# Four-deep buffer ring for the final combine phase: buffers, semaphores, loads and stores on the sync queue, and the vector loop

A Trainium2 kernel in raw Bass, reviewed for correctness before it was run.

## The reference

~~~python
import numpy as np
import jax
import jax.numpy as jnp
def _softmax(x, axis=-1):
    return jax.nn.softmax(x, axis=axis)
def _gelu(x):
    return jax.nn.gelu(x, approximate=True)
def _silu(x):
    return jax.nn.silu(x)
def _sigmoid(x):
    return jax.nn.sigmoid(x)
def _layernorm(x, axis=-1, eps=1e-05):
    m = jnp.mean(x, axis=axis, keepdims=True)
    v = jnp.var(x, axis=axis, keepdims=True)
    return (x - m) / jnp.sqrt(v + eps)
def _scatter_add(tgt, idx, src, axis=0):
    return tgt.at[idx].add(src)
def _segment_sum(src, seg, n):
    return jax.ops.segment_sum(src, seg, n)
kernel_name = 'mk_adj_ffn_d1_adj_r2_6b087c'
def setup_inputs(seed: int=0):
    np.random.seed(seed)
    _w = jnp.asarray
    def _rec_inputs():
        import jax
        import jax.numpy as jnp
        _gk = jax.random.key(seed)
        x = 7.22e-05 + 1 * jax.random.normal(jax.random.fold_in(_gk, 1), (128, 64, 256), jnp.float32)
        _w = (1.0 + jnp.arange(64, dtype=jnp.float32)) ** (-0.5)
        _w = _w / _w.mean()
        _pij = jnp.clip(0.0625 * _w[:, None] * _w[None, :], 0.0, 1.0)
        _a = jax.random.uniform(jax.random.fold_in(_gk, 2), (128, 64, 64)) < _pij
        _a = jnp.logical_or(_a, jnp.swapaxes(_a, -1, -2))
        _a = jnp.logical_or(_a, jnp.eye(64, dtype=bool))
        _af = _a.astype(jnp.float32)
        _af = _af * jax.random.uniform(jax.random.fold_in(_gk, 3), (128, 64, 64), jnp.float32, 0.05, 1)
        adj = _af
        return (x, adj)
    x, adj = _rec_inputs()
    def _L0_gnn_setup():
        import jax, jax.numpy as jnp
        import numpy as np
        EMBED_DIM = 256
        NUM_HEADS = 8
        HEAD_DIM = EMBED_DIM // NUM_HEADS
        SCALE = HEAD_DIM ** (-0.5)
        B, S = (16, 512)
        key = jax.random.key(seed)
        ks = jax.random.split(key, 12)
        init = lambda k, shape: jax.random.normal(k, shape, dtype=jnp.float32) * EMBED_DIM ** (-0.5)
        return {'x': jax.random.normal(ks[0], (B, S, EMBED_DIM), dtype=jnp.float32), 'adj_matrix': jax.random.uniform(ks[1], (B, S, S), dtype=jnp.float32), 'bond_matrix': jax.random.uniform(ks[2], (B, S, S), dtype=jnp.float32), 'Wq': init(ks[3], (EMBED_DIM, EMBED_DIM)), 'bq': jnp.zeros((EMBED_DIM,), jnp.float32), 'Wk': init(ks[4], (EMBED_DIM, EMBED_DIM)), 'bk': jnp.zeros((EMBED_DIM,), jnp.float32), 'Wv': init(ks[5], (EMBED_DIM, EMBED_DIM)), 'bv': jnp.zeros((EMBED_DIM,), jnp.float32), 'Wo': init(ks[6], (EMBED_DIM, EMBED_DIM)), 'bo': jnp.zeros((EMBED_DIM,), jnp.float32), 'seq_len': S}
    _L0_gnn_all = _L0_gnn_setup()
    _L0_gnn_in = {k: v for k, v in _L0_gnn_all.items() if k in ('Wq', 'bq', 'Wk', 'bk', 'Wv', 'bv', 'Wo', 'bo')}
    del _L0_gnn_all
    def _L0_ffn_setup():
        import jax, jax.numpy as jnp
        import numpy as np
        EPS = 1e-05
        TOP_K = 2
        def _moe_forward(x, Wg, W1, b1, W2, b2, gamma, beta):
            B, S, D = x.shape
            xf = x.reshape(-1, D)
            logits = xf @ Wg
            topv, topi = jax.lax.top_k(logits, TOP_K)
            gate_w = jax.nn.softmax(topv, axis=-1)
            h = jax.nn.relu(jnp.einsum('td,edh->teh', xf, W1) + b1[None])
            y = jnp.einsum('teh,ehd->ted', h, W2) + b2[None]
            mu = jnp.mean(y, axis=-1, keepdims=True)
            var = jnp.mean((y - mu) ** 2, axis=-1, keepdims=True)
            y = (y - mu) / jnp.sqrt(var + EPS) * gamma[None] + beta[None]
            y_sel = jnp.take_along_axis(y, topi[:, :, None], axis=1)
            out = jnp.sum(gate_w[:, :, None] * y_sel, axis=1)
            return out.reshape(B, S, D)
        key = jax.random.key(seed)
        ks = jax.random.split(key, 8)
        B, S, D, H, E = (4, 1024, 256, 256, 8)
        sd = lambda fan_in: 1.0 / np.sqrt(fan_in)
        x = jax.random.normal(ks[0], (B, S, D), dtype=jnp.float32)
        Wg = jax.random.uniform(ks[1], (D, E), jnp.float32, -sd(D), sd(D))
        W1 = jax.random.uniform(ks[2], (E, D, H), jnp.float32, -sd(D), sd(D))
        b1 = jax.random.uniform(ks[3], (E, H), jnp.float32, -sd(D), sd(D))
        W2 = jax.random.uniform(ks[4], (E, H, D), jnp.float32, -sd(H), sd(H))
        b2 = jax.random.uniform(ks[5], (E, D), jnp.float32, -sd(H), sd(H))
        gamma = jnp.ones((E, D), jnp.float32)
        beta = jnp.zeros((E, D), jnp.float32)
        return {'x': x, 'Wg': Wg, 'W1': W1, 'b1': b1, 'W2': W2, 'b2': b2, 'gamma': gamma, 'beta': beta}
    _L0_ffn_all = _L0_ffn_setup()
    _L0_ffn_in = {k: v for k, v in _L0_ffn_all.items() if k in ('Wg', 'W1', 'b1', 'W2', 'b2', 'gamma', 'beta')}
    del _L0_ffn_all
    return {'x': x, 'adj': adj, 'L0_gnn_Wq': _L0_gnn_in['Wq'], 'L0_gnn_bq': _L0_gnn_in['bq'], 'L0_gnn_Wk': _L0_gnn_in['Wk'], 'L0_gnn_bk': _L0_gnn_in['bk'], 'L0_gnn_Wv': _L0_gnn_in['Wv'], 'L0_gnn_bv': _L0_gnn_in['bv'], 'L0_gnn_Wo': _L0_gnn_in['Wo'], 'L0_gnn_bo': _L0_gnn_in['bo'], 'L0_ffn_Wg': _L0_ffn_in['Wg'], 'L0_ffn_W1': _L0_ffn_in['W1'], 'L0_ffn_b1': _L0_ffn_in['b1'], 'L0_ffn_W2': _L0_ffn_in['W2'], 'L0_ffn_b2': _L0_ffn_in['b2'], 'L0_ffn_gamma': _L0_ffn_in['gamma'], 'L0_ffn_beta': _L0_ffn_in['beta']}
def reference(x, adj, L0_gnn_Wq, L0_gnn_bq, L0_gnn_Wk, L0_gnn_bk, L0_gnn_Wv, L0_gnn_bv, L0_gnn_Wo, L0_gnn_bo, L0_ffn_Wg, L0_ffn_W1, L0_ffn_b1, L0_ffn_W2, L0_ffn_b2, L0_ffn_gamma, L0_ffn_beta):
    import jax
    import jax.numpy as jnp
    def _L0_gnn_ref(x, adj_matrix, bond_matrix, Wq, bq, Wk, bk, Wv, bv, Wo, bo, seq_len):
        import jax, jax.numpy as jnp
        import numpy as np
        EMBED_DIM = 256
        NUM_HEADS = 8
        HEAD_DIM = EMBED_DIM // NUM_HEADS
        SCALE = HEAD_DIM ** (-0.5)
        B, S = (16, 512)
        b = x.shape[0]
        def proj(W, bias):
            y = jnp.einsum('bse,fe->bsf', x, W) + bias
            return y.reshape(b, seq_len, NUM_HEADS, HEAD_DIM).transpose(0, 2, 1, 3)
        q, k, v = (proj(Wq, bq), proj(Wk, bk), proj(Wv, bv))
        scores = jnp.einsum('bhqd,bhkd->bhqk', q, k) * SCALE
        mask = (adj_matrix + bond_matrix)[:, None, :, :]
        scores = scores * mask
        attn = jax.nn.softmax(scores, axis=-1)
        ctx = jnp.einsum('bhqk,bhkd->bhqd', attn, v)
        ctx = ctx.transpose(0, 2, 1, 3).reshape(b, seq_len, EMBED_DIM)
        return jnp.einsum('bse,fe->bsf', ctx, Wo) + bo
    def _L0_ffn_ref(x, Wg, W1, b1, W2, b2, gamma, beta):
        import jax, jax.numpy as jnp
        import numpy as np
        EPS = 1e-05
        TOP_K = 2
        def _moe_forward(x, Wg, W1, b1, W2, b2, gamma, beta):
            B, S, D = x.shape
            xf = x.reshape(-1, D)
            logits = xf @ Wg
            topv, topi = jax.lax.top_k(logits, TOP_K)
            gate_w = jax.nn.softmax(topv, axis=-1)
            h = jax.nn.relu(jnp.einsum('td,edh->teh', xf, W1) + b1[None])
            y = jnp.einsum('teh,ehd->ted', h, W2) + b2[None]
            mu = jnp.mean(y, axis=-1, keepdims=True)
            var = jnp.mean((y - mu) ** 2, axis=-1, keepdims=True)
            y = (y - mu) / jnp.sqrt(var + EPS) * gamma[None] + beta[None]
            y_sel = jnp.take_along_axis(y, topi[:, :, None], axis=1)
            out = jnp.sum(gate_w[:, :, None] * y_sel, axis=1)
            return out.reshape(B, S, D)
        return _moe_forward(x, Wg, W1, b1, W2, b2, gamma, beta)
    x = x + _L0_gnn_ref(_layernorm(x, axis=-1), adj, adj, L0_gnn_Wq, L0_gnn_bq, L0_gnn_Wk, L0_gnn_bk, L0_gnn_Wv, L0_gnn_bv, L0_gnn_Wo, L0_gnn_bo, 64)
    x = x + _L0_ffn_ref(_layernorm(x, axis=-1), L0_ffn_Wg, L0_ffn_W1, L0_ffn_b1, L0_ffn_W2, L0_ffn_b2, L0_ffn_gamma, L0_ffn_beta)
    return x
_drawn_inputs = setup_inputs
def setup_inputs(seed=0):
    import zlib
    import numpy as np
    out = dict(_drawn_inputs(seed))
    spreads = {'L0_gnn_bq': (0.0, 0.1),
     'L0_gnn_bk': (0.0, 0.1),
     'L0_gnn_bv': (0.0, 0.1),
     'L0_gnn_bo': (0.0, 0.1),
     'L0_ffn_gamma': (1.0, 0.2),
     'L0_ffn_beta': (0.0, 0.1)}
    factors = {}
    for name, (base, spread) in spreads.items():
        noise = np.random.default_rng([zlib.crc32(name.encode()), seed]).standard_normal(out[name].shape)
        drawn = base * np.exp(spread * noise) if base else spread * noise
        out[name] = jnp.asarray(drawn.astype(out[name].dtype))
    for name, factor in factors.items():
        out[name] = (out[name] * factor).astype(out[name].dtype)
    return out
~~~

## The kernel before

This version passed the check below.

Parts that the change does not touch are left out, as marked.

~~~python
import concourse.bass as bass
from concourse import mybir
from contextlib import ExitStack
def gnn_moe_kernel(nc, x, adj, Wq, bq, Wk, bk, Wv, bv, Wo, bo, Wg, W1, b1, W2, b2, gamma, beta, out):
    F32 = mybir.dt.float32
    BF16 = mybir.dt.bfloat16
    I32 = mybir.dt.int32
    U32 = mybir.dt.uint32
    ALU = mybir.AluOpType
    ACT = mybir.ActivationFunctionType
    AX = mybir.AxisListType.X
    ds = bass.ds
    P = 128
    B, S, D = x.shape
    E, _, HID = W1.shape
    T = B * S
    TILES = T // P
    PAIRS = TILES // 2
    KC = D // P
    HEADS = 8
    HD = D // HEADS
    HPC = P // HD
    SCALE = float(HD) ** -0.5
    EPS = 1e-5
    TOPK = 2
    BLK = 256
    BH = BLK // P
    CAP = T + BLK
    IDLE = E * CAP
    ROWS = IDLE + BLK
    NB = TOPK * T // BLK + E
    ROW = D + 1
    NOWHERE = TOPK * T
    RB = 4
    ROUTE = 9
    PLACE = 4
    TABLE_STEPS = 15
# ... lines 38 to 40 left out
    rows_dram = nc.dram_tensor("expert_rows", (ROWS, ROW), F32).ap()
    y_dram = nc.dram_tensor("expert_out", (TOPK * T, D), F32).ap()
    y_tiles = y_dram.rearrange("(s t p) d -> p s t d", s=TOPK, p=P)
    ctx = ExitStack()
    with ctx:
        def sb(name, shape, dt=F32):
            return ctx.enter_context(nc.sbuf_tensor(name, shape, dt))
        def sem(name):
            return ctx.enter_context(nc.semaphore(name))
# ... lines 50 to 86 left out
        pr = [sb(f"pr{j}", [P, HEADS, S]) for j in range(2)]
        mx = sb("mx", [P, 2, HEADS])
        sums = sb("sums", [P, 2, HEADS])
        rsum = sb("rsum", [P, 2, HEADS])
        pT = [sb(f"pT{j}", [P, HEADS // 2, P]) for j in range(2)]
        cT = [sb(f"cT{j}", [P, KC, P]) for j in range(2)]
        h2T = sb("h2T", [P, KC, 2 * P])
        lgT = sb("lgT", [E, 2 * P])
        lg = sb("lg", [P, 2, E])
        top8 = sb("top8", [P, 2, 8])
        top = sb("top", [P, TILES * TOPK])
        topi = sb("topi", [P, 2, 8], U32)
        topf = sb("topf", [P, 2, TOPK])
        hot = sb("hot", [P, 2, TOPK, E])
        cnt = sb("cnt", [P, 2, E], BF16)
        cum = sb("cum", [P, 3, E], BF16)
        place = sb("place", [P, 2, E])
        picked = sb("picked", [P, 2, TOPK, E])
        posf = sb("posf", [P, 2, TOPK])
        pos = [sb(f"pos{i}", [P, 2, TOPK], U32) for i in range(2)]
        rw = [sb(f"rw{i}", [P, 2, TOPK, ROW]) for i in range(2)]
        gd = sb("gd", [P, TILES])
        ge = sb("ge", [P, TILES])
        gates = sb("gates", [P, TILES, TOPK])
        tot = sb("tot", [1, E])
        first_pad = sb("first_pad", [1, E + 1], I32)
        nblk_i = sb("nblk_i", [1, E], I32)
        nblk = sb("nblk", [1, E])
        zero8 = sb("zero8", [1, E])
        ends = sb("ends", [1, E])
        blk_no = sb("blk_no", [1, NB])
        past = sb("past", [1, NB, E])
        past_n = sb("past_n", [1, NB, E])
        exp_f = sb("exp_f", [1, NB])
        skip = sb("skip", [1, NB])
        start_f = sb("start_f", [1, NB])
        start_t = sb("start_t", [1, NB], I32)
        exp_t = sb("exp_t", [1, NB], I32)
        pad = sb("pad", [P, BH, ROW])
        dst = [sb(f"dst{i}", [P, BH], U32) for i in range(RB)]
        xg = [sb(f"xg{i}", [P, BH, ROW]) for i in range(RB)]
        w1 = [sb(f"w1_{i}", [P, KC, HID]) for i in range(2)]
        xgT, h1T, yb, yo = ([ad[:, (2 * n + i) * 2 * D:(2 * n + i + 1) * 2 * D].rearrange("p (a d) -> p a d", a=2)
                             for i in range(2)] for n in range(4))
        stat3 = [sb(f"stat3_{i}", [P, BH, 6]) for i in range(2)]
        mv3 = [sb(f"mv3_{i}", [P, BH, 2]) for i in range(2)]
        ve3 = sb("ve3", [P, BH])
        rstd3 = [sb(f"rstd3_{i}", [P, BH]) for i in range(2)]
        wn = [w1[0], w1[1]] + [g[:, :, :].rearrange("p a c -> p (a c)")[:, 0:KC * D].rearrange("p (c e) -> p c e", c=KC)
                               for g in xg[0:2]]
        bank = [ctx.enter_context(nc.psum_tensor(f"bank{i}", [P, 512], F32)) for i in range(8)]
        bT, bQ, bK, bV, bS0, bS1, bP0, bP1 = bank
        bS = [bS0, bS1]
        bP = [bP0, bP1]
        LT = 2 * P
        RK = LT + 2 * E
        weights_in = sem("weights_in")
        moe_in = sem("moe_in")
        w_natural = sem("w_natural")
        w_turned = sem("w_turned")
        w_ready = sem("w_ready")
        consts = sem("consts")
        pool_steps = sem("pool_steps")
        consts_all = sem("consts_all")
        x_in = [sem(f"x_in{i}") for i in range(2)]
        ln1_stats = sem("ln1_stats")
        ln1_var = sem("ln1_var")
        ln1_eps = sem("ln1_eps")
        ln1_rstd = sem("ln1_rstd")
        h_ready = sem("h_ready")
        h_turned = sem("h_turned")
        hT_ready = sem("hT_ready")
        q_done = sem("q_done")
        k_done = sem("k_done")
        v_done = sem("v_done")
        qT_ready = sem("qT_ready")
        kd_ready = sem("kd_ready")
        v_ready = sem("v_ready")
        v_swapped = [sem(f"v_swapped{i}") for i in range(2)]
        scores_done = sem("scores_done")
        masked = sem("masked")
        row_max = sem("row_max")
        shifted = sem("shifted")
        exp_done = sem("exp_done")
        row_sum = sem("row_sum")
        row_rsum = sem("row_rsum")
        probs_ready = sem("probs_ready")
        probs_turned = sem("probs_turned")
        pT_ready = sem("pT_ready")
        ctx_done = sem("ctx_done")
        cT_ready = sem("cT_ready")
        o_done = sem("o_done")
        xb_ready = sem("xb_ready")
        res_ready = sem("res_ready")
        ln2_stats = sem("ln2_stats")
        ln2_var = sem("ln2_var")
        ln2_eps = sem("ln2_eps")
        ln2_rstd = sem("ln2_rstd")
        rows_ready = sem("rows_ready")
        h2_turned = sem("h2_turned")
        h2T_ready = sem("h2T_ready")
        lgT_done = sem("lgT_done")
        lgT_ready = sem("lgT_ready")
        lg_done = sem("lg_done")
        top_kept = sem("top_kept")
        pick0 = sem("pick0")
        route = sem("route")
        cnt_ready = sem("cnt_ready")
        rank_done = sem("rank_done")
        place_steps = sem("place_steps")
        pos_ready = sem("pos_ready")
        dst_ready = sem("dst_ready")
        rows_out = [sem(f"rows_out{i}") for i in range(2)]
        table = sem("table")
        total_done = sem("total_done")
        gate_exp = sem("gate_exp")
        gates_steps = sem("gates_steps")
        pads_out = sem("pads_out")
        xg_in = [sem(f"xg_in{i}") for i in range(RB)]
        w1_in = [sem(f"w1_in{i}") for i in range(2)]
        xg_turned = sem("xg_turned")
        xgT_ready = sem("xgT_ready")
        dst_kept = sem("dst_kept")
        h1_done = sem("h1_done")
        h1T_ready = sem("h1T_ready")
        y_done = sem("y_done")
        yb_ready = sem("yb_ready")
        ln3_stats = sem("ln3_stats")
        ln3_var = sem("ln3_var")
        ln3_eps = sem("ln3_eps")
        ln3_rstd = sem("ln3_rstd")
        y_norm = sem("y_norm")
        y_scaled = sem("y_scaled")
        yo_ready = sem("yo_ready")
        y_out = [sem(f"y_out{i}") for i in range(RB)]
        yc_in = [sem(f"yc_in{i}") for i in range(2)]
        added0 = sem("added0")
        added1 = sem("added1")
        out_done = sem("out_done")
        def pairs(eng, body):
            body(0, 0, 0, True, False)
            with eng.Fori(0, (PAIRS - 2) // 2) as i:
                body(i * 2 + 1, i, 1, False, False)
                body(i * 2 + 2, i + 1, 0, False, False)
            body(PAIRS - 1, (PAIRS - 1) // 2, (PAIRS - 1) % 2, False, True)
        def blocks(eng, body):
            for i in range(RB):
                body(i, 0, i)
            with eng.Fori(1, NB // RB - 1) as q:
                for r in range(RB):
                    body(q * RB + r, q, r)
            for i in range(NB - RB, NB):
                body(i, NB // RB - 1, i % RB)
        passed = {}
        def wait_apart(eng, signal, value):
            if eng.engine not in passed:
                passed[eng.engine] = sem(f"passed_{len(passed)}")
            eng.wait_ge(signal, value)
            eng.sem_inc(passed[eng.engine], 1)
        block = ctx.enter_context(nc.Block())
        @block.sync
        def _(sp):
            def load_pair(p, half, par):
                if not (isinstance(p, int) and p < 2):
                    sp.wait_ge(x_in[par], half * 32)
                sp.dma_start(xr[:, ds(p * (2 * D), 2 * D)].rearrange("p (t d) -> p t d", d=D),
                             xt[:, ds(p * 2, 2), :]).then_inc(x_in[par], 16)
                sp.dma_start(ad[:, ds(p * (2 * S), 2 * S)].rearrange("p (t k) -> p t k", k=S),
                             adjt[:, ds(p * 2, 2), :]).then_inc(x_in[par], 16)
            load_pair(0, 0, 0)
            for i, w in enumerate((Wq, Wk, Wv, Wo)):
                sp.dma_start(wn[i][:, :, :], w.rearrange("(c p) e -> p c e", p=P)).then_inc(w_natural, 16)
            load_pair(1, 0, 1)
            def swap_v(p, par):
                sp.wait_ge(v_ready, p + 1)
                for to, at in ((0, S), (S, 0)):
                    sp.dma_start(vs[par][to:to + S, :, :], vn[par][at:at + S, :, :]).then_inc(v_swapped[par], 16)
            swap_v(0, 0)
            load_pair(2, 1, 0)
            swap_v(1, 1)
            load_pair(3, 1, 1)
            with sp.Fori(0, (PAIRS - 4) // 2) as i:
                for k in range(2):
                    swap_v(i * 2 + (2 + k), k)
                    load_pair(i * 2 + (4 + k), i + 2, k)
            swap_v(PAIRS - 2, 0)
            swap_v(PAIRS - 1, 1)
            sp.wait_ge(consts_all, 1)
            sp.wait_ge(table, 2)
            sp.wait_ge(rows_out[0], 32 * TOPK * (PAIRS // 2))
            sp.wait_ge(rows_out[1], 32 * TOPK * (PAIRS // 2))
            for e in range(E + 1):
                at = sp.value_load(first_pad[0:1, e:e + 1], min_val=0, max_val=IDLE)
                sp.dma_start(rows_dram[ds(at, BLK), :].rearrange("(a p) c -> p a c", p=P), pad[:, :, :])\
                    .then_inc(pads_out, 16)
            sp.wait_ge(pads_out, 16 * (E + 1))
            sp.wait_ge(table, TABLE_STEPS)
            def load_block(i, q, r):
                at = sp.value_load(start_t[0:1, ds(i, 1)], min_val=0, max_val=IDLE)
                if not (isinstance(i, int) and i < RB):
                    sp.wait_ge(xg_turned, i - (RB - 1))
                    sp.wait_ge(dst_kept, i - (RB - 1))
                sp.dma_start(xg[r][:, :, :], rows_dram[ds(at, BLK), :].rearrange("(a p) c -> p a c", p=P))\
                    .then_inc(xg_in[r], 16)
                ex = sp.value_load(exp_t[0:1, ds(i, 1)], min_val=0, max_val=E - 1)
                if not (isinstance(i, int) and i < 2):
                    sp.wait_ge(h1_done, i - 1)
                sp.dma_start(w1[r % 2][:, :, :], W1.rearrange("e (c p) h -> p (e c) h", p=P)[:, ds(ex * KC, KC), :])\
                    .then_inc(w1_in[r % 2], 16)
            blocks(sp, load_block)
            for r in range(RB):
                sp.wait_ge(y_out[r], 16 * BH * (NB // RB))
            yc = [xgT[0], h1T[0]], [xgT[1], h1T[1]]
            def load_out(p, half, par):
                if not (isinstance(p, int) and p < 2):
                    sp.wait_ge(added1, (p - 1) * 2)
                for s in range(TOPK):
                    sp.dma_start(yc[par][s][:, :, :], y_tiles[:, s, ds(p * 2, 2), :]).then_inc(yc_in[par], 16)
            def store(p):
                sp.wait_ge(added1, p * 2 + 2)
                sp.dma_start(ot[:, ds(p * 2, 2), :],
                             xr[:, ds(p * (2 * D), 2 * D)].rearrange("p (t d) -> p t d", d=D)).then_inc(out_done, 16)
            load_out(0, 0, 0)
            load_out(1, 0, 1)
            with sp.Fori(0, (PAIRS - 2) // 2) as i:
                for k in range(2):
                    store(i * 2 + k)
                    load_out(i * 2 + (2 + k), i + 1, k)
            store(PAIRS - 2)
            store(PAIRS - 1)
            sp.wait_ge(out_done, 16 * PAIRS)
        @block.gpsimd
        def _(pool):
            steps = [0]
            def step(ins):
                steps[0] += 1
                ins.then_inc(pool_steps, 1)
                pool.wait_ge(pool_steps, steps[0])
            step(nc.gpsimd.memset(half_neg[:, :], -0.5))
            step(nc.gpsimd.memset(eps[:, :], EPS))
            step(nc.gpsimd.memset(two_pairs[:, :], 4 * P))
            step(nc.gpsimd.memset(no_shift[:, :], 0))
            step(nc.gpsimd.memset(ident[:, :], 0.0))
            nc.gpsimd.affine_select(out=ident[:, :], in_=ident[:, :], compare_op=ALU.not_equal, fill=1.0, base=0,
                                    pattern=[[-1, P]], channel_multiplier=1).then_inc(consts, 1)
            def ln1(p):
                pool.wait_ge(ln1_var, p * 2 + 2)
                nc.gpsimd.tensor_tensor(ve[:, :], mv[:, :, 1], eps[:, :], ALU.add).then_inc(ln1_eps, 1)
                pool.wait_ge(ln1_eps, p + 1)
                nc.gpsimd.tensor_tensor(rstd[:, :], ve[:, :], half_neg[:, :], ALU.pow).then_inc(ln1_rstd, 1)
            ln1(0)
            step(nc.gpsimd.memset(kd[:, :], 0.0))
            step(nc.gpsimd.memset(ones[:, :], 1.0))
            step(nc.gpsimd.memset(before[:, :], 1.0))
            step(nc.gpsimd.affine_select(out=before[:, :], in_=before[:, :], compare_op=ALU.is_gt, fill=0.0, base=0,
                                         pattern=[[1, P]], channel_multiplier=-1))
            for row, stride in ((expert_no[:, :], 1), (region[:, :], CAP), (blk_no[:, :], 1)):
                step(nc.gpsimd.iota(row, pattern=[[stride, row.shape[1]]], base=0, channel_multiplier=0,
                                    allow_small_or_imprecise_dtypes=True))
            step(nc.gpsimd.memset(cum[:, :, :], 0.0))
            step(nc.gpsimd.memset(zero8[:, :], 0.0))
            for i in range(2):
                nc.gpsimd.iota(rw[i][:, :, :, D:ROW].bitcast(I32), pattern=[[P, 2], [T, TOPK], [0, 1]],
                               base=(i - 2) * 2 * P, channel_multiplier=1).then_inc(dst_ready, 1)
            step(nc.gpsimd.memset(pad[:, :, 0:D], 0.0))
            step(nc.gpsimd.memset(pad[:, :, D:ROW].bitcast(I32), NOWHERE))
            nc.gpsimd.memset(first_pad[:, :], IDLE).then_inc(consts_all, 1)
            ln1(1)
            def ln2(p):
                pool.wait_ge(ln2_var, p * 2 + 2)
                nc.gpsimd.tensor_tensor(ve2[:, :], mv2[:, :, 1], eps[:, :], ALU.add).then_inc(ln2_eps, 1)
                pool.wait_ge(ln2_eps, p + 1)
                nc.gpsimd.tensor_tensor(rstd2[:, :], ve2[:, :], half_neg[:, :], ALU.pow).then_inc(ln2_rstd, 1)
            def scatter(p, half, par):
                pool.wait_ge(pos_ready, p + 1)
                wait_apart(pool, rows_ready, (p + 1) * 4)
                for j in range(2):
                    for s in range(TOPK):
                        nc.gpsimd.indirect_dma_start(rows_dram, bass.IndirectOffsetOnAxis(ap=pos[par][:, j, s:s + 1], axis=0),
                                                     rw[par][:, j, s, :], None).then_inc(rows_out[par], 16)
            def next_dst(p, half, par):
                if isinstance(p, int) and p < 2:
                    pool.wait_ge(dst_ready, 2)
                else:
                    pool.wait_ge(rows_out[par], half * (32 * TOPK))
                v = rw[par][:, :, :, D].bitcast(I32)
                nc.gpsimd.tensor_tensor(v, v, two_pairs[:, :].rearrange("p (j s) -> p j s", j=2), ALU.add)\
                    .then_inc(dst_ready, 1)
            def body(p, half, par, ahead=True):
                pool.wait_ge(h_ready, p * 2 + 2)
                for j in range(2):
                    xj = xr[:, ds(p * (2 * D) + j * D, D)]
                    nc.gpsimd.tensor_tensor(xj, xj, bo_r[:, :], ALU.add).then_inc(xb_ready, 1)
                if not (isinstance(p, int) and p == 0):
                    next_dst(p - 1, half - 1 + par, 1 - par)
                    ln2(p - 1)
                for j in range(2):
# ... lines 384 to 387 left out
                if ahead:
                    ln1(p + 2)
                if not (isinstance(p, int) and p < 2):
                    scatter(p - 2, half - 1, par)
            pool.wait_ge(weights_in, 16 * 5)
            for p in range(4):
                body(p, p // 2, p % 2)
            with pool.Fori(0, (PAIRS - 6) // 2) as i:
                for k in range(2):
                    body(i * 2 + (4 + k), i + 2, k)
# ... lines 398 to 403 left out
            def ln3(i, r):
                if not (isinstance(i, int) and i == 0):
                    pool.wait_ge(ln3_rstd, i)
                pool.wait_ge(ln3_var, i * 2 + 2)
# ... lines 408 to 410 left out
            def put(i, r):
                wait_apart(pool, yo_ready, i + 1)
                for a in range(BH):
                    nc.gpsimd.indirect_dma_start(
                        y_dram, bass.IndirectOffsetOnAxis(ap=dst[r][:, a:a + 1], axis=0),
                        yo[r % 2][:, a, :], None, bounds_check=NOWHERE - 1, oob_is_err=False).then_inc(y_out[r], 16)
            def keep_dst(i, q, r):
                if not (isinstance(i, int) and i < RB):
                    pool.wait_ge(y_out[r], q * (16 * BH))
                pool.wait_ge(xg_in[r], q * 16 + 16)
# ... lines 421 to 424 left out
            def blk(i, q, r):
                if not (isinstance(i, int) and i + 2 >= NB):
                    keep_dst(i + 2, q + (r + 2) // RB, (r + 2) % RB)
                ln3(i, r)
                if not (isinstance(i, int) and i == 0):
                    put(i - 1, (r - 1) % RB)
            blocks(pool, blk)
            put(NB - 1, (NB - 1) % RB)
        @block.scalar
        def _(act):
# ... lines 435 to 489 left out
            evac_k(0)
            def body(p, half, par, first, last):
                if not last:
                    evac_h(p + 1)
# ... lines 494 to 505 left out
                evac_c(p, 1)
            pairs(act, body)
            evac_h2(PAIRS - 1)
            evac_lgT(PAIRS - 1)
# ... lines 510 to 513 left out
            def evac_x(i, r):
                act.wait_ge(xg_turned, i + 1)
                nc.scalar.copy(xgT[r % 2][:, :, :], bank[r % 2][:, :].rearrange("p (c t) -> p c t", c=KC)).then_inc(xgT_ready, 1)
            def relu(i, r):
                ex = act.value_load(exp_t[0:1, ds(i, 1)], min_val=0, max_val=E - 1)
                act.wait_ge(h1_done, i + 1)
                for c in range(KC):
                    nc.scalar.activation(h1T[r % 2][:, c, :], bank[2 + r % 2][:, c * BLK:(c + 1) * BLK], ACT.Relu,
                                         bias=b1_c[:, ds(ex * KC + c, 1)]).then_inc(h1T_ready, 1)
            evac_x(0, 0)
            evac_x(1, 1)
            relu(0, 0)
            def blk(i, q, r):
                if not (isinstance(i, int) and i + 1 >= NB):
                    relu(i + 1, (r + 1) % RB)
                if not (isinstance(i, int) and i + 2 >= NB):
                    evac_x(i + 2, (r + 2) % RB)
            blocks(act, blk)
        @block.vector
        def _(dve):
            def ln_stats(xj, st, mvj, j, stats, var, n):
                nc.vector.bn_stats(st[:, j, :], xj).then_inc(stats, 1)
            def ln1_a(p, half, par):
                wait_apart(dve, x_in[par], half * 32 + 32)
                for j in range(2):
                    nc.vector.bn_stats(stat[:, j, :], xr[:, ds(p * (2 * D) + j * D, D)]).then_inc(ln1_stats, 1)
# ... lines 540 to 542 left out
            def ln1_b(p):
                if not (isinstance(p, int) and p == 0):
                    dve.wait_ge(h_turned, p)
                dve.wait_ge(ln1_rstd, p + 1)
# ... lines 547 to 553 left out
            def residual(p):
                for j in range(2):
                    dve.wait_ge(o_done, p * 2 + j + 1)
                    if j == 0:
                        dve.wait_ge(xb_ready, p * 2 + 2)
                    xj = xr[:, ds(p * (2 * D) + j * D, D)]
                    nc.vector.tensor_tensor(xj, bP[j][:, KC * P:], xj, ALU.add).then_inc(res_ready, 1)
            def mask_scores(p, j):
                dve.wait_ge(scores_done, p * 2 + j + 1)
# ... lines 563 to 625 left out
            def find_place(p, par):
# ... lines 627 to 642 left out
                nc.vector.tensor_copy(pos[par][:, :, :], posf[:, :, :]).then_inc(pos_ready, 1)
            def prepare(p, half, par):
                ln1_a(p, half, par)
                ln1_b(p)
            ln1_a(0, 0, 0)
# ... lines 648 to 652 left out
            dve.wait_ge(consts_all, 1)
            def body(p, half, par, first, last, second=False):
                if not (first or second):
                    choose(p - 2)
# ... lines 657 to 674 left out
                if not (first or second):
                    find_place(p - 2, par)
                if not (last or (isinstance(p, int) and p + 2 >= PAIRS)):
                    prepare(p + 2, half + 1, par)
            body(0, 0, 0, True, False)
            body(1, 0, 1, False, False, True)
            with dve.Fori(0, (PAIRS - 4) // 2) as i:
                for k in range(2):
                    body(i * 2 + (2 + k), i + 1, k, False, False)
# ... lines 684 to 716 left out
            tab(nc.vector.tensor_scalar(exp_t[:, :], exp_f[:, :], float(E - 1), None, ALU.min))
            assert tabs[0] == TABLE_STEPS
            tv = top[:, :].rearrange("p (t n) -> p t n", n=TOPK)
            dve.wait_ge(top_kept, PAIRS)
            nc.vector.tensor_tensor(gd[:, :], tv[:, :, 1], tv[:, :, 0], ALU.subtract).then_inc(gates_steps, 1)
            dve.wait_ge(gate_exp, 1)
            nc.vector.tensor_scalar(gd[:, :], ge[:, :], 1.0, None, ALU.add).then_inc(gates_steps, 1)
            dve.wait_ge(gates_steps, 2)
            nc.vector.reciprocal(gates[:, :, 0], gd[:, :]).then_inc(gates_steps, 1)
            dve.wait_ge(gates_steps, 3)
            nc.vector.tensor_tensor(gates[:, :, 1], ge[:, :], gates[:, :, 0], ALU.mult).then_inc(gates_steps, 1)
            dve.wait_ge(moe_in, 16 * 5)
            def add_b2(i, r):
                ex = dve.value_load(exp_t[0:1, ds(i, 1)], min_val=0, max_val=E - 1)
                if not (isinstance(i, int) and i < 2):
                    dve.wait_ge(yo_ready, i - 1)
                dve.wait_ge(y_done, i + 1)
                nc.vector.tensor_tensor(yb[r % 2][:, :, :], bank[4 + r % 2][:, :].rearrange("p (a d) -> p a d", a=BH),
                                        b2_r[:, ds(ex * D, D)].unsqueeze(1).broadcast_to([P, BH, D]), ALU.add)\
                    .then_inc(yb_ready, 1)
                wait_apart(dve, yb_ready, i + 1)
                for a in range(BH):
                    nc.vector.bn_stats(stat3[r % 2][:, a, :], yb[r % 2][:, a, :]).then_inc(ln3_stats, 1)
                for a in range(BH):
                    wait_apart(dve, ln3_stats, i * BH + a + 1)
                    nc.vector.bn_aggr(mv3[r % 2][:, a, :], stat3[r % 2][:, a, :]).then_inc(ln3_var, 1)
            def finish(i, q, r):
                ex = dve.value_load(exp_t[0:1, ds(i, 1)], min_val=0, max_val=E - 1)
                dve.wait_ge(ln3_rstd, i + 1)
                for a in range(BH):
                    nc.vector.tensor_scalar(yb[r % 2][:, a, :], yb[r % 2][:, a, :], mv3[r % 2][:, a, 0:1],
                                            rstd3[r % 2][:, a:a + 1], ALU.subtract, ALU.mult).then_inc(y_norm, 1)
                dve.wait_ge(y_norm, i * BH + BH)
                nc.vector.tensor_tensor(yb[r % 2][:, :, :], yb[r % 2][:, :, :],
                                        gamma_r[:, ds(ex * D, D)].unsqueeze(1).broadcast_to([P, BH, D]), ALU.mult)\
                    .then_inc(y_scaled, 1)
                dve.wait_ge(y_scaled, i + 1)
                if not (isinstance(i, int) and i < 2):
                    dve.wait_ge(y_out[(r - 2) % RB], (q + r // 2) * (16 * BH))
                nc.vector.tensor_tensor(yo[r % 2][:, :, :], yb[r % 2][:, :, :],
                                        beta_r[:, ds(ex * D, D)].unsqueeze(1).broadcast_to([P, BH, D]), ALU.add)\
                    .then_inc(yo_ready, 1)
            def blk(i, q, r):
                add_b2(i, r)
                if not (isinstance(i, int) and i == 0):
                    finish(i - 1, q if r else q - 1, (r - 1) % RB)
            blocks(dve, blk)
            finish(NB - 1, NB // RB - 1, RB - 1)
            yc = [xgT[0], h1T[0]], [xgT[1], h1T[1]]
            gv = gates[:, :, :].rearrange("p t s -> p (t s)")
            dve.wait_ge(gates_steps, 4)
            def combine(p, half, par, *_):
                dve.wait_ge(yc_in[par], half * 32 + 32)
                for s, done in enumerate((added0, added1)):
                    for j in range(2):
                        if s:
                            dve.wait_ge(added0, p * 2 + j + 1)
                        xj = xr[:, ds(p * (2 * D) + j * D, D)]
                        nc.vector.scalar_tensor_tensor(out=xj, in0=yc[par][s][:, j, :], scalar=gv[:, ds(p * 4 + (2 * j + s), 1)],
                                                       in1=xj, op0=ALU.mult, op1=ALU.add).then_inc(done, 1)
            pairs(dve, combine)
        @block.tensor
        def _(pe):
            mm = nc.tensor.matmul
            pe.wait_ge(consts, 1)
            pe.wait_ge(w_natural, 64)
            for i in range(4):
                for c in range(KC):
                    for f in range(D // P):
                        ins = nc.tensor.transpose(bank[4 + i][:, c * D + f * P:c * D + (f + 1) * P],
                                                  wn[i][:, f, c * P:(c + 1) * P], ident[:, :])
                ins.then_inc(w_turned, 1)
            def turn_h(p, first):
                pe.wait_ge(h_ready, p * 2 + 2)
                for c in range(KC):
                    for j in range(2):
                        ins = nc.tensor.transpose(bT[:, c * 2 * P + j * P:c * 2 * P + (j + 1) * P],
                                                  hn[:, j, c * P:(c + 1) * P], ident[:, :])
                ins.then_inc(h_turned, 1)
            def project(p, first):
                pe.wait_ge(hT_ready, p + 1)
                for w, dst, done in ((0, bQ, q_done), (1, bK, k_done)):
                    for f in range(KC):
                        for c in range(KC):
                            ins = mm(dst[:, f * 2 * P:(f + 1) * 2 * P], wT[:, w, c, f * P:(f + 1) * P], hT[:, c, :],
                                     start=(c == 0), stop=(c == KC - 1))
                    ins.then_inc(done, 1)
                if not first:
                    pe.wait_ge(v_ready, p)
                for j in range(2):
                    for c in range(KC):
                        ins = mm(bV[:, j * D:(j + 1) * D], hT[:, c, j * P:(j + 1) * P], wT[:, 2, c, :],
                                 start=(c == 0), stop=(c == KC - 1))
                ins.then_inc(v_done, 1)
            def scores(p, first):
                pe.wait_ge(qT_ready, p * 2 + 2)
                pe.wait_ge(kd_ready, p * (KC * HPC) + KC * HPC)
                for j in range(2):
                    if not first:
                        pe.wait_ge(masked, p * 2 + j - 1)
                    for c in range(KC):
                        for b in range(2):
                            g = 2 * j + b
                            ins = mm(bS[j][b * S:(b + 1) * S, c * HPC * S:(c + 1) * HPC * S],
                                     qT[:, c, g * S:(g + 1) * S],
                                     kd[:, (c * 4 + g) * HPC * S:(c * 4 + g + 1) * HPC * S], start=True, stop=True)
                    ins.then_inc(scores_done, 1)
            def turn_h2(p, par):
                pe.wait_ge(rows_ready, p * 4 + 4)
# ... lines 826 to 844 left out
            def turn_probs(p, j, first):
# ... lines 846 to 850 left out
                ins.then_inc(probs_turned, 1)
            def context(p, j, half, par):
                pe.wait_ge(pT_ready, p * 2 + j + 1)
                pe.wait_ge(v_ready, p + 1)
                wait_apart(pe, v_swapped[par], half * 32 + 32)
                for h in range(HEADS):
                    for b in range(2):
# ... lines 858 to 871 left out
            project(0, True)
            def body(p, half, par, first, last, second=False):
                scores(p, first)
                if not last:
# ... lines 876 to 886 left out
                turn_probs(p, 1, first)
                context(p, 0, half, par)
                if not first:
                    logits(p - 1)
                context(p, 1, half, par)
                if not first:
                    turn_logits(p - 1)
# ... lines 894 to 896 left out
            body(1, 0, 1, False, False, True)
            with pe.Fori(0, (PAIRS - 4) // 2) as i:
                for k in range(2):
                    body(i * 2 + (2 + k), i + 1, k, False, False)
# ... lines 901 to 912 left out
            def turn_x(i, q, r):
                pe.wait_ge(xg_in[r], q * 16 + 16)
                if not (isinstance(i, int) and i < 2):
                    pe.wait_ge(xgT_ready, i - 1)
                for c in range(KC):
# ... lines 918 to 921 left out
            def layer1(i, n, r):
                pe.wait_ge(xgT_ready, i + 1)
                pe.wait_ge(w1_in[r % 2], n * 16 + 16)
                if not (isinstance(i, int) and i < 2):
                    pe.wait_ge(h1T_ready, (i - 1) * KC)
                for f in range(KC):
                    for c in range(KC):
                        ins = mm(bank[2 + r % 2][:, f * BLK:(f + 1) * BLK], w1[r % 2][:, c, f * P:(f + 1) * P],
                                 xgT[r % 2][:, c, :], start=(c == 0), stop=(c == KC - 1))
                ins.then_inc(h1_done, 1)
            def layer2(i, r):
                ex = pe.value_load(exp_t[0:1, ds(i, 1)], min_val=0, max_val=E - 1)
                pe.wait_ge(h1T_ready, i * KC + KC)
                if not (isinstance(i, int) and i < 2):
                    pe.wait_ge(yb_ready, i - 1)
                for a in range(BH):
                    for c in range(KC):
                        ins = mm(bank[4 + r % 2][:, a * D:(a + 1) * D], h1T[r % 2][:, c, a * P:(a + 1) * P],
                                 w2[:, ds(ex * (KC * D) + c * D, D)], start=(c == 0), stop=(c == KC - 1))
                ins.then_inc(y_done, 1)
# ... lines 942 to 944 left out
            def blk(i, q, r):
                if not (isinstance(i, int) and i + 1 >= NB):
                    n = q * 2 + (r + 1) // 2
                    layer1(i + 1, n, (r + 1) % RB)
                if not (isinstance(i, int) and i + 2 >= NB):
                    turn_x(i + 2, q + (r + 2) // RB, (r + 2) % RB)
                layer2(i, r)
            blocks(pe, blk)
_INS = ['x', 'adj', 'L0_gnn_Wq', 'L0_gnn_bq', 'L0_gnn_Wk', 'L0_gnn_bk', 'L0_gnn_Wv', 'L0_gnn_bv', 'L0_gnn_Wo',
        'L0_gnn_bo', 'L0_ffn_Wg', 'L0_ffn_W1', 'L0_ffn_b1', 'L0_ffn_W2', 'L0_ffn_b2', 'L0_ffn_gamma', 'L0_ffn_beta']
def kernel(**inputs):
    import numpy as _np
    import concourse.bacc as _bacc
    from concourse import mybir as _mybir
    from concourse.bass_utils import run_bass_kernel_spmd as _run
    nc = _bacc.Bacc("TRN2", target_bir_lowering=False, num_devices=1)
    arrays, args = {}, []
    for name in _INS:
        a = _np.ascontiguousarray(inputs[name])
        arrays[f"in_{name}_dram"] = a
        args.append(nc.dram_tensor(f"in_{name}_dram", a.shape, _mybir.dt.from_np(a.dtype), kind="ExternalInput").ap())
    out = nc.dram_tensor("out_0_dram", inputs["x"].shape, _mybir.dt.float32, kind="ExternalOutput").ap()
# ... lines 967 to 970 left out
~~~

## The change

The last phase gathers the two expert outputs of each token pair from DRAM, scales them by their gates and adds them into the resident `xr` before it is stored. The change deepens prefetch there from two buffer pairs to four. It takes `yb` and `yo`, idle once the expert blocks are finished, as the third and fourth pairs beside `xgT` and `h1T`. The sync and vector engines both peel the first `RB` trips and then loop over rounds of four, with one load semaphore per slot.

~~~diff
--- before.py
+++ after.py
@@ -131,8 +131,9 @@
         stat3 = [sb(f"stat3_{i}", [P, BH, 6]) for i in range(2)]
         mv3 = [sb(f"mv3_{i}", [P, BH, 2]) for i in range(2)]
         ve3 = sb("ve3", [P, BH])
         rstd3 = [sb(f"rstd3_{i}", [P, BH]) for i in range(2)]
+        yc = [(xgT[0], h1T[0]), (xgT[1], h1T[1]), (yb[0], yb[1]), (yo[0], yo[1])]
         wn = [w1[0], w1[1]] + [g[:, :, :].rearrange("p a c -> p (a c)")[:, 0:KC * D].rearrange("p (c e) -> p c e", c=KC)
                                for g in xg[0:2]]
         bank = [ctx.enter_context(nc.psum_tensor(f"bank{i}", [P, 512], F32)) for i in range(8)]
         bT, bQ, bK, bV, bS0, bS1, bP0, bP1 = bank
@@ -218,9 +219,9 @@
         y_norm = sem("y_norm")
         y_scaled = sem("y_scaled")
         yo_ready = sem("yo_ready")
         y_out = [sem(f"y_out{i}") for i in range(RB)]
-        yc_in = [sem(f"yc_in{i}") for i in range(2)]
+        yc_in = [sem(f"yc_in{i}") for i in range(RB)]
         added0 = sem("added0")
         added1 = sem("added1")
         out_done = sem("out_done")
         def pairs(eng, body):
@@ -295,26 +296,25 @@
                     .then_inc(w1_in[r % 2], 16)
             blocks(sp, load_block)
             for r in range(RB):
                 sp.wait_ge(y_out[r], 16 * BH * (NB // RB))
-            yc = [xgT[0], h1T[0]], [xgT[1], h1T[1]]
-            def load_out(p, half, par):
-                if not (isinstance(p, int) and p < 2):
-                    sp.wait_ge(added1, (p - 1) * 2)
+            def load_out(p, q, r):
+                if not (isinstance(p, int) and p < RB):
+                    sp.wait_ge(added1, (p - (RB - 1)) * 2)
                 for s in range(TOPK):
-                    sp.dma_start(yc[par][s][:, :, :], y_tiles[:, s, ds(p * 2, 2), :]).then_inc(yc_in[par], 16)
+                    sp.dma_start(yc[r][s][:, :, :], y_tiles[:, s, ds(p * 2, 2), :]).then_inc(yc_in[r], 16)
             def store(p):
                 sp.wait_ge(added1, p * 2 + 2)
                 sp.dma_start(ot[:, ds(p * 2, 2), :],
                              xr[:, ds(p * (2 * D), 2 * D)].rearrange("p (t d) -> p t d", d=D)).then_inc(out_done, 16)
-            load_out(0, 0, 0)
-            load_out(1, 0, 1)
-            with sp.Fori(0, (PAIRS - 2) // 2) as i:
-                for k in range(2):
-                    store(i * 2 + k)
-                    load_out(i * 2 + (2 + k), i + 1, k)
-            store(PAIRS - 2)
-            store(PAIRS - 1)
+            for r in range(RB):
+                load_out(r, 0, r)
+            with sp.Fori(1, PAIRS // RB) as q:
+                for r in range(RB):
+                    store(q * RB + (r - RB))
+                    load_out(q * RB + r, q, r)
+            for p in range(PAIRS - RB, PAIRS):
+                store(p)
             sp.wait_ge(out_done, 16 * PAIRS)
         @block.gpsimd
         def _(pool):
             steps = [0]
@@ -761,21 +761,24 @@
                 if not (isinstance(i, int) and i == 0):
                     finish(i - 1, q if r else q - 1, (r - 1) % RB)
             blocks(dve, blk)
             finish(NB - 1, NB // RB - 1, RB - 1)
-            yc = [xgT[0], h1T[0]], [xgT[1], h1T[1]]
             gv = gates[:, :, :].rearrange("p t s -> p (t s)")
             dve.wait_ge(gates_steps, 4)
-            def combine(p, half, par, *_):
-                dve.wait_ge(yc_in[par], half * 32 + 32)
+            def combine(p, q, r):
+                dve.wait_ge(yc_in[r], q * 32 + 32)
                 for s, done in enumerate((added0, added1)):
                     for j in range(2):
                         if s:
                             dve.wait_ge(added0, p * 2 + j + 1)
                         xj = xr[:, ds(p * (2 * D) + j * D, D)]
-                        nc.vector.scalar_tensor_tensor(out=xj, in0=yc[par][s][:, j, :], scalar=gv[:, ds(p * 4 + (2 * j + s), 1)],
+                        nc.vector.scalar_tensor_tensor(out=xj, in0=yc[r][s][:, j, :], scalar=gv[:, ds(p * 4 + (2 * j + s), 1)],
                                                        in1=xj, op0=ALU.mult, op1=ALU.add).then_inc(done, 1)
-            pairs(dve, combine)
+            for r in range(RB):
+                combine(r, 0, r)
+            with dve.Fori(1, PAIRS // RB) as q:
+                for r in range(RB):
+                    combine(q * RB + r, q, r)
         @block.tensor
         def _(pe):
             mm = nc.tensor.matmul
             pe.wait_ge(consts, 1)
~~~

## The check

The check is the build for the chip, then a run in the instruction-level simulator with its race detector on. The run must end, and the outputs must be finite and agree with the reference within bounds. The ways it can end:

A. it passes
B. a data race: two accesses to the same memory (SBUF, PSUM or DRAM) that nothing orders, a PSUM bank conflict among them
C. a semaphore race: a wait that different increments can meet, or an increment or clear that is not ordered with a wait and can change what the wait sees
D. deadlock or hang: instructions wait on each other for ever, whether the build finds the cycle, the simulator stops, or the run times out
E. NaN or inf turns up in an output or on the way
F. wrong values: finite, but they differ from the reference by more than the check allows
G. a read of memory that was never written or still holds another tile's data, or an access out of bounds
H. the build refuses the kernel: no space, an operand or instruction that the hardware rules do not allow, or a check of the builder such as low-precision accumulation
I. the chip stops the program with an error

## The review, before the run

Sizes: T = 8192, so TILES = 64 and PAIRS = 32. RB = 4 and NB = 72.

**Reuse of `yb` and `yo` (highest risk).** The old code never loaded into these buffers by DMA.
- `yb` is last read by the `tensor_tensor` in `finish` that increments `yo_ready`. Pool's `put` waits with `wait_apart(pool, yo_ready, i + 1)` and then issues the scatters, which increment `y_out[r]`.
- `yo` is read by those same scatters.
- Before any `load_out`, SP runs `sp.wait_ge(y_out[r], 16 * BH * (NB // RB))` for all four r. That is 16·2·18 = 576. Each r gets 18 blocks of two DMAs at 16 each, also 576, so the wait needs every scatter of every block, including the trailing `put(NB - 1, ...)`.
- The earlier `yb` writes and reads (`yb_ready`, `ln3_stats`, `y_norm`, `y_scaled`) are waited on before that last `yo_ready`. Slots 2 and 3 are therefore quiet, and all of `y_dram` has landed.
- Slots 0 and 1 rely on the same chain as before.

**Aliasing.** The eight views are disjoint 512-float slices of `ad`, covering 0 to 4096. No two ring slots overlap. Each view is [P, 2, 256], matching `y_tiles[:, s, ds(p * 2, 2), :]`.

**Slot reuse inside the ring.** `load_out(p)` overwrites what `combine(p-4)` read. Its wait is `added1 >= (p - (RB - 1)) * 2`, which is 2(p−3). `combine(p-4)` brings `added1` to 2(p−4)+2 = 2(p−3), so the values agree. For p = 4 the wait is 2, which is `combine(0)` complete. The s = 0 reads are covered because each s = 1 instruction waits for `added0 >= p * 2 + j + 1`.

**`yc_in[r]`.** Each load adds 32 through two DMAs, and `combine` waits for `q * 32 + 32`. Round q+1 on slot r is issued only after the round q combine has finished. Only one round is in flight per semaphore, so a later round cannot fill the count. The final value is 8·32 = 256.

**Loop trips.** `blocks` shows that `Fori(1, NB // RB - 1)` excludes its end. `Fori(1, PAIRS // RB)` therefore gives q = 1..7.
- DVE combines 0..3, then 4..31.
- SP loads 0..3, then 4..31. It stores 0..27 in the loop and 28..31 afterwards.
- There are 32 stores, so `out_done` reaches 16·32 = 512 as waited. 32 is divisible by 4, so no pair is left over.

**Negative constant.** `store(q * RB + (r - RB))` gives 0 at q = 1, r = 0, and its wait is then 2. The vector loop already uses `ds(q*4 - 1, 1)` through `finish(i - 1, ...)`, so offsets reduced by a constant are not new. The highest looped store is 27, within bounds.

**Deadlock.** SP issues four loads before its first `added1` wait. DVE needs only `yc_in[0]` to begin. Each later wait names an earlier combine whose load is already issued.

**`xr`.** `store(p)` waits for `added1 >= p * 2 + 2` before the DMA reads the pair. No later combine touches that pair.

**Scope and names.** `yc` is defined after `xgT, h1T, yb, yo` and is read as a closure in both engine bodies. The local redefinitions are removed from both.

**Resources.** There are two more semaphores, about a hundred in all against the 256 on the core, of which some are reserved. No new SBUF or PSUM is taken. Unrolling by four makes roughly 33 register values per DVE trip, fewer than the expert loop's four-way unroll already makes.

**Numerics.** The order s = 0 then s = 1, the gate index `p * 4 + (2 * j + s)` and the dtypes are unchanged.

The place that deserves the least trust is the hand-over of `yb` and `yo` from the expert loop to SP's loads. The total `y_out` count closes it.

Chances: A 93%, B 2%, C 1%, D 1%, E 0.3%, F 1%, G 0.4%, H 1%, I 0.3%.

Forecast: A.

## The result

The version passed the check.

## Which parts matter

Each of these was run through the same check:

- the change without its part at lines 222 to 222 (from `yc_in = [sem(f"yc_in{i}") for i in range(2)]`) of the kernel before: was refused by the build ("IndexError: list index out of range /   line 970, in kernel: gnn_moe_kernel(nc, *args, out) /   line 248, in gnn_moe_kernel: @block.sync")
- the change without its part at lines 299 to 304 (from `yc = [xgT[0], h1T[0]], [xgT[1], h1T[1]]`) of the kernel before: was refused by the build ("IndexError: tuple index out of range /   line 971, in kernel: gnn_moe_kernel(nc, *args, out) /   line 248, in gnn_moe_kernel: @block.sync")
- the change without its part at lines 765 to 769 (from `yc = [xgT[0], h1T[0]], [xgT[1], h1T[1]]`) of the kernel before: was refused by the build ("IndexError: tuple index out of range /   line 971, in kernel: gnn_moe_kernel(nc, *args, out) /   line 532, in gnn_moe_kernel: @block.vector")

## Why

The version passed. The sizes are T = 8192, PAIRS = 32, RB = 4 and NB = 72.

**Handing `yb` and `yo` to the loads.** The new slots are `(yb[0], yb[1]), (yo[0], yo[1])`.
- The last reader of `yb` is the `tensor_tensor` in `finish` that increments `yo_ready`.
- `put` waits with `wait_apart(pool, yo_ready, i + 1)` and then scatters out of `yo`, incrementing `y_out[r]`.
- Before any `load_out`, the sync queue runs `sp.wait_ge(y_out[r], 16 * BH * (NB // RB))` for all four r. The value is 16·2·18 = 576, which is exactly what 18 blocks per r produce. The wait needs the last scatter of every block, so all four slots are idle and `y_dram` is complete.
- A wait for one round less would let a load write `yo` under a scatter (not run).

**Reusing a slot in the ring.** `load_out(p)` waits for `added1` at `(p - (RB - 1)) * 2`, which is 2(p−3). That is the value `combine(p-4)` leaves. In the loop, `store(p-4)` stands before `load_out(p)` on the same queue and waits for `p * 2 + 2` of its own pair, the same 2(p−3). The order is thus held twice. A smaller value in `load_out` alone would be covered by the store. It would matter if the load were also moved ahead of the store (not run).

**One load semaphore per slot.** `yc_in` now has RB entries. Each round adds 32 and `combine` waits for `q * 32 + 32`. The next load on that slot follows the combine of this round, so only one round is in flight per semaphore. Had slots 0 and 2 shared a semaphore through `r % 2`, increments of the later load could have met the earlier wait. The Trainium skill's page "DMA: Bandwidth & Descriptors" describes this for two DMAs in flight on one semaphore (not run here).

**Trip counts.** `Fori(1, PAIRS // RB)` gives q = 1 to 7, since `blocks` shows that the end is exclusive.
- DVE combines 0–3 and then 4–31. SP loads the same pairs.
- SP stores 0–27 in the loop and 28–31 after it, so `out_done` reaches 512.
- If DVE alone had copied the bound `- 1` from `blocks`, `added1` would stop at 56. SP's `store(28)`, which stands after its loop, would wait for 58 for ever (not run).

**The runs with a part left out.** All three were refused by the build with an IndexError.
- With two `yc_in` semaphores, `load_out(2, 0, 2)` finds slot 2 in `yc` but no `yc_in[2]`, hence "list index out of range".
- With the old sync part, a local two-entry tuple `yc` hides the shared list and `yc[2]` fails: "tuple index out of range".
- With the old vector part, an identical tuple local to the vector body is indexed by 2 inside `combine`.

These runs show that the semaphores and the table that each engine indexes must widen with the loops; the shared `yc` line was not left out in any run. They stop in Python before any instruction runs, so they say nothing about the wait values. Those rest on the counts above and on the one passing run.

The evidence does not show whether the deeper prefetch is faster.

## On a chip

No run on a chip is shown. The ordering rests in the code on full counts (`y_out` at 576, `yc_in` at `q * 32 + 32`), and the Trainium skill's page "DMA: Bandwidth & Descriptors" says that a DMA's full increment means its data has landed. Real DMA timing, and any gain from four loads ahead, stay open.

## The review in hindsight

The forecast, A, was right. The deciding step was following `yb` and `yo` from `finish` through `yo_ready` and `put` to the total `y_out` count of 576. The review then matched the ring's wait with `added1` after `combine(p-4)` and counted the trips to 32 stores.

Three places were thinner. The sentence that the old code never loaded into these buffers by DMA is too wide: `yb` and `yo` are slices of `ad`, which `load_pair` fills by DMA in the first phase. The review credits slot reuse only to the wait in `load_out`. It missed that `store(q * RB + (r - RB))`, placed just before on the same queue, already waits for the same value. The order is therefore safer than described.

The figure "roughly 33 register values per DVE trip" is given without a count. The accepted build shows that the loop fits, but not that number.

The review noted that the local redefinitions of `yc` were removed from both engine bodies. The runs with those parts left out show that leaving either in place would have been refused by the build.

## What to carry to other kernels

When a ring is deepened, widen the buffer table, its semaphores and every engine's indexing together, and remove any local name that hides the new table. The partial versions here failed at build time on the first slot beyond the old depth. Give each slot with a load in flight its own semaphore, as the Trainium skill's page "DMA: Bandwidth & Descriptors" advises. Before lending an idle buffer to a new phase, compare the full count of its last user's semaphore with the wait that guards the first new write.
